# Attention followed by a top-2 mixture-of-experts feed-forward layer

A Trainium2 kernel in raw Bass, and a series of changes to it. Each change is traced through the code, then its result is given.

The kernel first runs attention batch by batch through `slots`, with the Sync, Pool, Scalar, Vector and Tensor queues working on neighbouring batches and passing data through SBUF, PSUM and DRAM scratch tensors. Routed rows are scattered to `zs`, and the Vector block then builds tables that assign row tiles to experts. Up to `T` tiles pass through the gated feed-forward part: the Tensor engine multiplies by weights held in the two halves of `W`, the Pool loads and splits expert weights, and results are stored to `ys`. At the end the expert rows of each batch are gathered from `ys`, added into `xres` and written to `out`. Explicit semaphores order every hand-over between the queues.

## The inputs

The reference program's inputs, by name, type and shape:

~~~text
x: float32 [16, 128, 512]
ctx_2048: float32 [16, 128, 512]
itok_B_779_1933: int32 [16]
L0_ffn_gate_w: float32 [8, 512]
L0_ffn_w1: float32 [8, 1024, 512]
L0_ffn_w2: float32 [8, 512, 1024]
L0_ffn_w3: float32 [8, 1024, 512]
~~~

## The kernel

This version passes the check below. Parts that the changes do not touch are left out, as marked.

~~~python
from contextlib import ExitStack
import numpy as np
import concourse.bass as bass
from concourse import mybir
ALU = mybir.AluOpType
ACT = mybir.ActivationFunctionType
F32 = mybir.dt.float32
BF16 = mybir.dt.bfloat16
I32 = mybir.dt.int32
U32 = mybir.dt.uint32
AX_X = mybir.AxisListType.X
P = 128
LOOP_FIRST, LOOP_LAST = 2, 6
LEAD = 4
ENGINE_STEPS = {"prep": 10, "keys": 4, "z": 4, "route_a": 6, "route_b": 5}
class Batch:
    def __init__(self, pair, parity, low, high):
        self.pair, self.parity = pair, parity
        self.low, self.high = low, high
    @property
    def n(self):
        return self.pair * 2 + self.parity
    def plus(self, k):
        p = self.parity + k
        return Batch(self.pair + p // 2, p % 2, self.low + k, self.high + k)
    def within(self, first, last):
        inside = first <= self.low and self.high <= last
        assert inside or self.high < first or self.low > last
        return inside
class Steps:
    def __init__(self, wait, sem, index, each):
        self.wait, self.sem, self.index, self.each, self.done = wait, sem, index, each, 0
    def step(self, instruction):
        self.done += 1
        instruction.then_inc(self.sem, 1)
        self.wait(self.sem, self.index * self.each + self.done)
    def end(self):
        assert self.done == self.each, (self.done, self.each)
def build(nc, x, ctx_kv, lengths, wpack, gate_t, out):
    B, HD, L = x.shape
    LK = ctx_kv.shape[2]
    H = 8
    DH = HD // H
    E, _, WLEN = wpack.shape
    D = L
    I = WLEN // (3 * D // P)
    KD, KI = D // P, I // P
    assert WLEN == KD * I * 2 + KI * D and HD == P and L == LK == 512
    SCALE = 1.0 / (64 ** 0.5 * float(np.log(20)))
    EPS = 1e-5
    TOK = B * P
    REG = TOK + P
    T = (2 * TOK + E * (P - 1)) // P
    SURE = 2 * TOK // P
    CH = 1024
    NCH = WLEN // CH
    CH2 = 2 * CH
    NCH2 = WLEN // CH2
    KROWS, MROW = 6 * DH, 6 * DH
    ROW = D + 2
    pd = nc.dram_tensor("parts_dram", [B, 2, P, 6, L], BF16, kind="Internal").ap()
    zs = nc.dram_tensor("slots_dram", [E * REG, ROW], F32, kind="Internal").ap()
    ys = nc.dram_tensor("expert_out_dram", [T * P, D], F32, kind="Internal").ap()
    sums_dram = nc.dram_tensor("sums_dram", [B, H, L], F32, kind="Internal").ap()
    recips_dram = nc.dram_tensor("recips_dram", [B, H, L], F32, kind="Internal").ap()
    maxima_dram = nc.dram_tensor("maxima_dram", [B, 2, H * L], BF16, kind="Internal").ap()
    with ExitStack() as cx:
        def sb(name, shape, dt):
            return cx.enter_context(nc.sbuf_tensor(name, shape, dt))
        def pb(name, shape, dt=F32):
            return cx.enter_context(nc.psum_tensor(name, shape, dt))
        def sem(name):
            return cx.enter_context(nc.semaphore(name))
        xres = sb("xres", [P, B, L], F32)
        W = sb("W", [P, 2 * 2 * WLEN], BF16)
# ... lines 76 to 85 left out
        U = sb("U", [P, 11264], F32)
# ... lines 87 to 148 left out
        rows_in = stage[:, :, :].rearrange("p a c -> p (a c)")
        xrow = rows_in[:, 0:2 * ROW].rearrange("p (b d) -> p b d", b=2)
        xb = rows_in[:, 1032:1544].bitcast(BF16).rearrange("p (s d) -> p s d", s=2)
        xT = U[:, 1024:2048].bitcast(BF16).rearrange("p (b s k t) -> p b s k t", b=2, s=2, k=KD)
        act_g = U[:, 2048:3072]
        hbuf = U[:, 3072:4096]
        hT = U[:, 4096:6144].bitcast(BF16).rearrange("p (b n s k t) -> p b n s k t", b=2, n=2, s=2, k=KI // 2)
        yb = U[:, 6144:7168].rearrange("p (b d) -> p b d", b=2)
        stage2 = U[:, 7168:11264].rearrange("p (b c) -> p b c", b=2)
        sc = [pb(f"scores{i}", [P, 512]) for i in range(2)]
        p1 = [pb(f"rows{i}", [P, 1024]) for i in range(2)]
        ob = pb("heads_out", [P, 512])
        misc = pb("misc", [P, 512])
        up = [[p1[0][:, 0:512], p1[1][:, 0:512]], [p1[0][:, 512:1024], p1[1][:, 512:1024]]]
        names = """setup numbered consts rows_set gate_in len_in ln_ready sb_ready table_chain
            prep_steps keys_steps first_keys first_scale first_steps z_steps route_a_steps route_b_steps queries_out keys_out
            sums_out rec_out m_out den_in rec_in m_in cv_in p1_ready p1_used scores_ready exp_done pv_done
            og_ready vt_ps vt_ready u_ready us_ready t_ready x1_ready x1_kept zt_ps zt_ready
            gate_ready gate_used mask_ready rank_ready rank_used idx_ready rec_ready st1_steps
            st2_steps st1_ready st2_ready prep_done z_ready mt_ready m_steps m_ready chunk_steps
            chunk2_steps w_ready tab_ready zero_out tiles_done x_hi x_lo up_ready silu_done h_ready
            h_hi h_lo yb_ready pool_held dve_held sp_held act_held out_done last_ready last_counted needs_ready row_gate margin_ready row_steps gate_steps row_read rows_zero zero_act
            attn_done cnt_ready zero_ready tables_done cv_zero table_prep""".split()
        S = {n: sem(n) for n in names}
        loads = [sem(f"loads{i}") for i in range(2)]
        st_in = [[sem(f"stack{i}{j}") for j in range(2)] for i in range(2)]
        slots_out = [sem(f"slots_out{i}") for i in range(2)]
        w_in = [sem(f"w_in{i}") for i in range(2)]
        w2_in = [sem(f"w2_in{i}") for i in range(2)]
        xrow_in = [sem(f"xrow_in{i}") for i in range(2)]
        xt_in = [sem(f"xt_in{i}") for i in range(2)]
        ht_in = [sem(f"ht_in{i}") for i in range(2)]
        y_out = [sem(f"y_out{i}") for i in range(2)]
        first_in = [sem(f"first_in{i}") for i in range(4)]
        second_in = [sem(f"second_in{i}") for i in range(4)]
        def slots(engine, body):
            for b in range(-3, 2 * LOOP_FIRST):
                body(Batch(b // 2, b % 2, b, b))
            with engine.Fori(LOOP_FIRST, LOOP_LAST) as i:
                for par in range(2):
                    body(Batch(i, par, 2 * LOOP_FIRST + par, 2 * LOOP_LAST - 2 + par))
            for b in range(2 * LOOP_LAST, B + 2):
                body(Batch(b // 2, b % 2, b, b))
        N_CONST = 9
        block = cx.enter_context(nc.Block())
        @block.sync
        def _(sp):
            sp.dma_start(len_i[:, :], lengths.partition_broadcast(P)).then_inc(S["len_in"], 16)
            sp.dma_start(gw[:, :, :], gate_t.rearrange("(k p) e -> p k e", p=P)).then_inc(S["gate_in"], 16)
            def reload(b, half_h):
                heads = slice(4 * half_h, 4 * half_h + 4)
                for n, stacked in enumerate((qs, ks)):
                    sp.dma_start(stacked[0:KROWS, b.parity, heads, :],
                                 pd[bass.ds(b.n, 1), n, 4 * DH * half_h:4 * DH * (half_h + 1)].rearrange(
                                     "o (h d) c q -> (o d c) h q", h=4)).then_inc(st_in[b.parity][half_h], 16)
            def store_parts(b, n):
                dst = pd[bass.ds(b.n, 1), n].rearrange("o p c q -> (o p) c q")
                src = parts[:, b.parity]
                for first, count, part in ((0, 3, 0), (3, 2, 1), (5, 1, 2)):
                    values = src[:, 0:count, :] if n == 0 else \
                        src[:, 3 + part:4 + part, :].to_broadcast([P, count, L])
                    sp.dma_start(dst[:, first:first + count, :], values).then_inc(S[("queries_out", "keys_out")[n]], 16)
            def slot(b):
# ... lines 212 to 232 left out
                        sp.dma_start(sums_dram[bass.ds(pv.n, 1), 4 * g:4 * g + 4].rearrange("o h q -> (o h) q"),
                                     og[16:113:32, g, :]).then_inc(S["sums_out"], 16)
                    sp.wait_ge(S["sums_out"], b.n * 32)
                    sp.dma_start(den[:, :], sums_dram[bass.ds(pv.n, 1)].rearrange("o h (p f) -> (o h p) f", f=32)) \
                        .then_inc(S["den_in"], 16)
                if ahead2:
                    sp.wait_ge(S["prep_done"], b.n + 3)
                    sp.nop().then_inc(S["sp_held"], 1)
                    store_parts(pbt, 0)
                    sp.wait_ge(S["keys_out"], b.n * 48 + 144)
                    sp.nop().then_inc(S["sp_held"], 1)
                    sp.wait_ge(S["queries_out"], b.n * 48 + 144)
                    sp.nop().then_inc(S["sp_held"], 1)
                    if b.within(0, B - 1):
                        sp.wait_ge(S["scores_ready"], b.n * 32 + 16)
                    reload(pbt, 0)
                if behind:
                    sp.wait_ge(S["rec_ready"], b.n)
                    sp.dma_start(recips_dram[bass.ds(pv.n, 1)].rearrange("o h (p f) -> (o h p) f", f=32),
                                 rden[:, :]).then_inc(S["rec_out"], 16)
                if behind:
                    sp.wait_ge(S["rec_out"], b.n * 16)
                    sp.nop().then_inc(S["sp_held"], 1)
                    if b.within(2, B):
                        sp.wait_ge(S["t_ready"], b.n - 1)
                        sp.nop().then_inc(S["sp_held"], 1)
                    sp.dma_start(rb[:, :], recips_dram[bass.ds(pv.n, 1)].rearrange("o h q -> (o h) q")
                                 .unsqueeze(1).to_broadcast([H, DH, L])).then_inc(S["rec_in"], 16)
                if nb.within(0, B - 1):
# ... lines 262 to 276 left out
            def load_row(t, par, later=True):
                if later:
                    sp.wait_ge(S["row_read"], t - 1)
                    sp.nop().then_inc(S["sp_held"], 1)
                r = sp.value_load(tab[0:1, 0, bass.ds(t, 1)], min_val=0, max_val=E * REG - P)
                sp.dma_start(xrow[:, par, :], zs[bass.ds(r, P), :]).then_inc(xrow_in[par], 16)
            def turn_x(t, par, first=False):
                sp.wait_ge(S["x_lo"], t + 1)
                if not first:
                    sp.wait_ge(S["up_ready"], t * 2 - 2)
                sp.nop().then_inc(S["sp_held"], 1)
                sp.dma_start_transpose(xT[:, par].rearrange("p s k t -> p (s k) t"),
                                       xb[:, :, :].rearrange("p s d -> p (s d)")).then_inc(xt_in[par], 16)
            def turn_h(t, par, first=False):
                for n in range(2):
                    sp.wait_ge(S["h_lo"], t * 2 + n + 1)
                    if not first and n == 0:
                        sp.nop().then_inc(S["sp_held"], 1)
                        sp.wait_ge(S["tiles_done"], t)
                    sp.nop().then_inc(S["sp_held"], 1)
                    sp.dma_start_transpose(hT[:, par, n].rearrange("p s k t -> p (s k) t"),
                                           hb[:, n].rearrange("p s i -> p (s i)")).then_inc(ht_in[n], 16)
            def store_tile(t, par):
                sp.wait_ge(S["yb_ready"], t + 1)
                sp.dma_start(ys[bass.ds(t * P, P), :], yb[:, par, :]).then_inc(y_out[par], 16)
            def step(t, par, first=False, x=True, row=True):
                turn_h(t, par, first)
                if x:
                    turn_x(t + 2, par)
                if row:
                    load_row(t + 4, par)
                if not first:
                    store_tile(t - 1, 1 - par)
            sp.dma_start(xrow[:, 0, :], zs[0:P, :]).then_inc(xrow_in[0], 16)
            turn_x(0, 0, first=True)
            sp.wait_ge(S["zero_out"], 16 * (1 + T - SURE + E // 2))
            sp.wait_ge(S["zero_act"], 16 * (E // 2))
            sp.wait_ge(S["tab_ready"], 1)
            load_row(1, 1, later=False)
            load_row(2, 0)
# ... lines 317 to 319 left out
            with sp.Fori(0, (T - 5) // 2) as i:
                step(i * 2 + 1, 1)
                step(i * 2 + 2, 0)
            step(T - 4, 1, row=False)
            step(T - 3, 0, row=False)
            step(T - 2, 1, x=False, row=False)
            step(T - 1, 0, x=False, row=False)
            store_tile(T - 1, 0)
            for b in range(B):
                sp.wait_ge(second_in[b % 4], b // 4 * 16 + 16)
                sp.dma_start(out[b:b + 1].rearrange("o p d -> p o d"), xres[:, b:b + 1, :]) \
                    .then_inc(S["out_done"], 16)
            sp.wait_ge(S["out_done"], 16 * B)
        @block.gpsimd
        def _(pool):
            g = nc.gpsimd
            def hold(semaphore, value):
                pool.wait_ge(semaphore, value)
                g.nop().then_inc(S["pool_held"], 1)
            c = S["consts"]
            g.memset(mhalf[:, :], -0.5).then_inc(c, 1)
            g.memset(zero[:, :], 0.0).then_inc(c, 1)
            hold(c, 2)
            def constants():
# ... lines 344 to 361 left out
                hold(c, N_CONST)
            def high_low(steps, dst_hi, dst_lo, src, tmp=None, moving=False):
                if moving:
                    steps.step(g.tensor_tensor(dst_hi, src, zero[:, :].to_broadcast(src.shape), ALU.add))
                else:
                    steps.step(g.tensor_scalar(dst_hi, src, 1.0, 0.0, ALU.mult, ALU.add))
                steps.step(g.tensor_tensor(tmp if tmp is not None else dst_lo, src, dst_hi, ALU.subtract))
            def split_chunk(n, n_pair, par):
                steps = Steps(hold, S["chunk_steps"], n, 2)
                hold(w_in[par], n_pair * 16 + 16)
                col = n * CH
                high_low(steps, W[:, bass.ds(col, CH)], W[:, bass.ds(col + WLEN, CH)], stage[:, par, :], moving=True)
                steps.end()
            def slot(b):
# ... lines 376 to 403 left out
                if b.within(1, 1):
                    for n in range(2):
                        pool.dma_start(stage[:, n, :], wpack[0, :, n * CH:(n + 1) * CH]).then_inc(w_in[n], 16)
                if b.within(2, 1 + NCH):
                    n = b.n - 2
# ... lines 409 to 412 left out
                    if b.within(1 + NCH, 1 + NCH):
                        g.nop().then_inc(S["w_ready"], 1)
                lb = b.plus(3)
                if lb.within(1, 1):
# ... lines 417 to 427 left out
                if pv2.within(0, B - 1):
                    hold(S["idx_ready"], b.n - 1)
                    g.tensor_copy(z[:, b.parity, D + 1:D + 2],
                                  experts2[:, bass.ds(pv2.n, 1), 0:1].rearrange("p o a -> p (o a)")) \
                        .then_inc(S["row_steps"], 1)
                    hold(S["row_steps"], b.n - 1)
                    hold(S["row_gate"], b.n - 1)
                    for a in range(2):
                        pool.indirect_dma_start(
                            out=zs[:, :], out_offset=bass.IndirectOffsetOnAxis(ap=idx[:, b.parity, a:a + 1], axis=0),
                            in_=z[:, b.parity, :], in_offset=None).then_inc(slots_out[b.parity], 16)
                if b.within(0, 0):
                    g.memset(z[:, 0, :], 0.0).then_inc(S["rows_zero"], 1)
                    hold(S["rows_zero"], 1)
                    pool.dma_start(zs[0:P, :], z[:, 0, :]).then_inc(S["zero_out"], 16)
                    for t in range(SURE, T):
                        pool.dma_start(ys[t * P:(t + 1) * P, :], z[:, 0, 0:D]).then_inc(S["zero_out"], 16)
                pv = b.plus(-1)
                if pv.within(0, B - 1):
                    hold(S["us_ready"], b.n)
                    hold(S["rec_in"], b.n * 16)
                    g.tensor_tensor(us[:, :], us[:, :], rb[:, :], ALU.mult).then_inc(S["t_ready"], 1)
                    hold(S["t_ready"], b.n)
                    xr = xres[:, bass.ds(pv.n, 1), :].rearrange("p o q -> p (o q)")
# ... lines 452 to 466 left out
            def expert(e, e_par):
                def load(ch):
                    pool.dma_start(stage2[:, ch % 2, :], wpack[bass.ds(e, 1), :, ch * CH2:(ch + 1) * CH2].rearrange(
                        "o p c -> p (o c)")).then_inc(w2_in[ch % 2], 16)
                for ch in range(2):
                    load(ch)
                for ch in range(NCH2):
                    steps = Steps(hold, S["chunk2_steps"], (e - 1) * NCH2 + ch, 2)
                    hold(w2_in[ch % 2], (e - 1) * (8 * NCH2) + (16 * (ch // 2) + 16))
                    col = e_par * half + ch * CH2
                    high_low(steps, W[:, col:col + CH2], W[:, col + WLEN:col + WLEN + CH2], stage2[:, ch % 2, :])
                    steps.end()
                    if ch + 2 < NCH2:
                        load(ch + 2)
                g.nop().then_inc(S["w_ready"], 1)
            hold(S["cv_zero"], 1)
            hold(S["zero_ready"], 1)
            for e in range(0, E, 2):
                r = pool.value_load(etab[0:1, 0, e:e + 1], min_val=0, max_val=E * REG - P)
                pool.dma_start(zs[bass.ds(r, P), :], cv[:, :]).then_inc(S["zero_out"], 16)
            hold(S["attn_done"], 1)
            hold(S["tables_done"], 1)
            for par in range(2):
                hold(xt_in[par], 16)
            expert(1, 1)
            with pool.Fori(1, E // 2) as i:
                for par in range(2):
                    e = i * 2 + par
                    last = pool.value_load(etab[0:1, 1, bass.ds(e - 2, 1)], min_val=1, max_val=T + 1)
                    hold(S["tiles_done"], last)
                    expert(e, par)
            hold(S["needs_ready"], 1)
            hold(S["x1_kept"], B)
            def add(b, a, landed):
                pool.indirect_dma_start(
                    out=xres[:, b, :], out_offset=None, in_=ys[:, :],
                    in_offset=bass.IndirectOffsetOnAxis(ap=fidx[:, b, a:a + 1], axis=0), compute_op=ALU.add) \
                    .then_inc(landed[b % 4], 16)
            def add_second(b):
                hold(first_in[b % 4], b // 4 * 16 + 16)
                add(b, 1, second_in)
            for b in range(B):
                for par in range(2):
                    stored = pool.value_load(btab[0:1, par, b:b + 1], min_val=16, max_val=16 * ((T + 1) // 2))
                    hold(y_out[par], stored)
                if b >= 4:
                    hold(second_in[b % 4], b // 4 * 16)
                add(b, 0, first_in)
                if b >= 2:
                    add_second(b - 2)
            add_second(B - 2)
            add_second(B - 1)
        @block.scalar
        def _(act):
            s = nc.scalar
            act.wait_ge(S["len_in"], 16)
            s.activation(len_f[:, :], len_i[:, :], ACT.Copy).then_inc(S["ln_ready"], 1)
            act.wait_ge(S["ln_ready"], 1)
            s.activation(sb_col[:, :], len_f[:, :], ACT.Ln).then_inc(S["ln_ready"], 1)
            def slot(b):
                nb, pv, pv2 = b.plus(1), b.plus(-1), b.plus(-2)
# ... lines 528 to 535 left out
                def exps(w, us_):
                    if not full:
                        return
                    for u in us_:
                        j, kk = u // 2, u % 2
                        if u == 0 and (w >= 2 or b.within(1, B - 1)):
                            act.wait_ge(S["pv_done"], b.n * 4 + (w - 1))
                        act.wait_ge(S["scores_ready"], b.n * 32 + (8 * w + u + 1))
                        s.activation(probs[:, w % 2, j, kk, :], sc[u % 2][:, :], ACT.Exp) \
                            .then_inc(S["exp_done"], 1)
                def take_out(bb, gr):
                    act.wait_ge(S["pv_done"], bb.n * 4 + 2 * gr + 2)
                    if bb.within(1, B - 1):
                        act.wait_ge(S["u_ready"], bb.n)
                        act.wait_ge(S["sums_out"], bb.n * 32)
                    s.activation(og[:, gr, :], ob[:, :], ACT.Copy).then_inc(S["og_ready"], 1)
# ... lines 552 to 567 left out
                if pv.within(0, B - 1):
                    act.wait_ge(S["u_ready"], b.n)
                    if pv.within(1, B - 1):
                        act.wait_ge(S["z_ready"], b.n - 1)
                        s.nop().then_inc(S["act_held"], 1)
                        act.wait_ge(S["x1_kept"], b.n - 1)
                    s.activation(us[:, :], misc[:, :], ACT.Copy).then_inc(S["us_ready"], 1)
                exps(1, range(4, 8))
                if pv2.within(0, B - 1):
                    act.wait_ge(S["margin_ready"], b.n - 1)
                    s.activation(z[:, b.parity, D:D + 1], margin[:, b.parity:b.parity + 1], ACT.Exp) \
                        .then_inc(S["row_gate"], 1)
                exps(2, range(6))
                if full:
# ... lines 582 to 585 left out
                if pv.within(0, B - 1):
                    act.wait_ge(S["x1_ready"], b.n)
                    s.activation(xres[:, bass.ds(pv.n, 1), :].rearrange("p o q -> p (o q)"), us[:, :], ACT.Copy) \
                        .then_inc(S["x1_kept"], 1)
            slots(act, slot)
            s.activation(len_f[:, 0:1], zero[:, :], ACT.Silu).then_inc(S["table_prep"], 1)
            act.wait_ge(S["cv_zero"], 1)
            act.wait_ge(S["zero_ready"], 1)
            for e in range(1, E, 2):
                r = act.value_load(etab[0:1, 0, e:e + 1], min_val=0, max_val=E * REG - P)
                act.dma_start(zs[bass.ds(r, P), :], cv[:, :]).then_inc(S["zero_act"], 16)
            def x_high(t, par, first=False):
                act.wait_ge(xrow_in[par], (t - par) * 8 + 16)
                if not first:
                    act.wait_ge(xt_in[1 - par], (t - 1 - (1 - par)) * 8 + 16)
                s.activation(xb[:, 0, :], xrow[:, par, 0:D], ACT.Copy).then_inc(S["x_hi"], 1)
            def tile(t, par, first=False, x=True):
                if not first:
                    act.wait_ge(S["h_ready"], t * 2)
                for n in range(2):
                    act.wait_ge(S["up_ready"], t * 2 + n + 1)
                    s.activation(act_g[:, n * 512:(n + 1) * 512], up[n][0], ACT.Silu).then_inc(S["silu_done"], 1)
                if x:
                    x_high(t + 2, par)
# ... lines 610 to 618 left out
        def _(dve):
# ... lines 620 to 635 left out
            def slot(b):
                nb, pv, pv2, ahead2 = b.plus(1), b.plus(-1), b.plus(-2), b.plus(2)
                def maxima(ks_):
                    for i in ks_:
                        k = (i + LEAD) % 16
                        bb = nb if i + LEAD < 16 else ahead2
                        if not bb.within(0, B - 1):
                            continue
                        if k == 0 and bb.within(2, B - 1):
                            dve.wait_ge(S["mt_ready"], bb.n - 1)
                        dve.wait_ge(S["p1_ready"], bb.n * 16 + (k + 1))
                        v.tensor_reduce(nm[:, bb.parity, 2 * k:2 * k + 2],
                                        p1[k % 2][:, :].rearrange("p (c k) -> p c k", c=2), AX_X, ALU.max,
                                        negate=True).then_inc(S["p1_used"], 1)
# ... lines 650 to 700 left out
                if routes:
                    row = rows[:, bass.ds(pv2.n, 1), :].rearrange("p o a -> p (o a)")
                    b_steps.step(v.tensor_reduce(row, place[:, 0:2, :], AX_X, ALU.add))
                    if b.within(4, B + 1):
                        dve.wait_ge(slots_out[pv2.parity], pv2.pair * 32)
                    v.nop().then_inc(S["dve_held"], 1)
                    b_steps.step(v.tensor_copy(idx[:, b.parity, :], row))
                    b_steps.end()
# ... lines 709 to 745 left out
                if pv.within(0, B - 1):
# ... lines 747 to 752 left out
                    if pv.within(1, B - 1):
                        dve.wait_ge(S["z_ready"], b.n - 1)
                    v.nop().then_inc(S["dve_held"], 1)
                    v.bn_aggr(mv2[:, :], st2[:, :]).then_inc(S["st2_ready"], 1)
                maxima(range(14, 15))
# ... lines 758 to 761 left out
            def take_y(t, par, early=False):
                dve.wait_ge(S["tiles_done"], t + 2)
                if not early:
                    dve.wait_ge(y_out[par], (t - par) * 8)
                v.tensor_scalar(yb[:, par, :], ob[:, :], gates[:, bass.ds(t, 1)], None, ALU.mult).then_inc(S["yb_ready"], 1)
            def x_low(t, par):
                dve.wait_ge(S["x_hi"], t + 1)
                v.tensor_tensor(xb[:, 1, :], xrow[:, par, 0:D], xb[:, 0, :], ALU.subtract).then_inc(S["x_lo"], 1)
            def row_gates(t, par):
                other, first = xrow[:, par, D:D + 1], xrow[:, par, D + 1:D + 2]
                own = gates[:, bass.ds(t, 1)]
                v.tensor_scalar(own, first, expt[:, bass.ds(t, 1)], other, ALU.is_equal, ALU.max) \
                    .then_inc(S["gate_steps"], 1)
                v.tensor_scalar(total[:, :], other, 1.0, None, ALU.add).then_inc(S["row_read"], 1)
                dve.wait_ge(S["row_read"], t + 1)
                v.nop().then_inc(S["dve_held"], 1)
                v.reciprocal(total[:, :], total[:, :]).then_inc(S["gate_steps"], 1)
                dve.wait_ge(S["gate_steps"], t * 3 + 2)
                v.nop().then_inc(S["dve_held"], 1)
                v.tensor_tensor(own, own, total[:, :], ALU.mult).then_inc(S["gate_steps"], 1)
                dve.wait_ge(S["gate_steps"], t * 3 + 3)
                v.nop().then_inc(S["dve_held"], 1)
            st = Steps(dve.wait_ge, S["table_chain"], 1, 7)
            link = st.step
            dve.wait_ge(S["pv_done"], 4 * B)
            chosen = experts2[:, :, :].rearrange("p b a -> p (b a)").unsqueeze(2)
            link(v.tensor_tensor(c3, numbers[:, :].unsqueeze(1).to_broadcast([P, 2 * B, E]),
                                 chosen.to_broadcast([P, 2 * B, E]), ALU.is_equal))
            link(v.tensor_tensor(last_b[:, :], c3[:, 0:2 * B:2, E - 1], c3[:, 1:2 * B:2, E - 1], ALU.add))
            v.nop().then_inc(S["last_ready"], 1)
            dve.wait_ge(S["cnt_ready"], 1)
            cnt = misc[:, 0:E]
# ... lines 794 to 814 left out
            link(v.tensor_scalar(tab[:, 3, :], tio[:, 0, :], cum[:, E - 1:E], None, ALU.is_le))
            v.nop().then_inc(S["tab_ready"], 1)
            link(v.tensor_tensor(tbase, cum, tiles, ALU.subtract))
            link(v.scalar_tensor_tensor(base, tbase, -float(P), first_rows[:, :], ALU.mult, ALU.add))
# ... lines 819 to 825 left out
            def tile(t, par, first=False, early=False, x=True):
                for n in range(2):
                    half_h = hbuf[:, n * 512:(n + 1) * 512]
                    dve.wait_ge(S["silu_done"], t * 2 + n + 1)
                    if not first:
                        dve.wait_ge(S["h_lo"], t * 2 + n - 1)
                    v.tensor_tensor(half_h, up[n][1], act_g[:, n * 512:(n + 1) * 512], ALU.mult) \
                        .then_inc(S["h_ready"], 1)
                    dve.wait_ge(S["h_ready"], t * 2 + n + 1)
                    if not first:
                        dve.wait_ge(ht_in[n], t * 16)
                    v.tensor_copy(hb[:, n, 0, :], half_h).then_inc(S["h_hi"], 1)
                    dve.wait_ge(S["h_hi"], t * 2 + n + 1)
                    v.tensor_tensor(hb[:, n, 1, :], half_h, hb[:, n, 0, :], ALU.subtract).then_inc(S["h_lo"], 1)
                if x:
                    x_low(t + 2, par)
                    row_gates(t + 2, par)
                if not first:
                    take_y(t - 1, 1 - par, early)
            def stores_needed():
                order = tio[:, 0, 0:B]
                dve.wait_ge(S["last_counted"], 1)
                link(v.tensor_tensor(until, order.unsqueeze(2).to_broadcast([P, B, B]),
                                     order.unsqueeze(1).to_broadcast([P, B, B]), ALU.is_ge))
                link(v.tensor_tensor(until, until, sc[0][:, 0:B].unsqueeze(1).to_broadcast([P, B, B]), ALU.mult))
                link(v.tensor_reduce(cum_b, until, AX_X, ALU.add))
                link(v.tensor_tensor(until, cum_b.unsqueeze(2).to_broadcast([P, B, B]),
                                     tio[:, 1, 0:B].unsqueeze(1).to_broadcast([P, B, B]), ALU.is_gt))
                link(v.tensor_reduce(need_b, until, AX_X, ALU.add))
                link(v.tensor_scalar(need_b, need_b, before_last[:, 0:1], None, ALU.add))
                link(v.tensor_copy(odd_i, need_b))
                link(v.tensor_scalar(odd_i, odd_i, 1, None, ALU.bitwise_and))
                link(v.tensor_copy(odd_b, odd_i))
                for par, op in enumerate((ALU.add, ALU.subtract)):
                    link(v.tensor_tensor(parts_b, need_b, odd_b, op))
                    link(v.tensor_scalar(btab[:, par, :], parts_b, 8.0, None, ALU.mult))
                v.nop().then_inc(S["needs_ready"], 1)
            x_low(1, 1)
            row_gates(0, 0)
            row_gates(1, 1)
            tile(0, 0, first=True)
            tile(1, 1, early=True)
            stores_needed()
            tile(2, 0, early=True)
            with dve.Fori(1, (T - 3) // 2) as i:
                tile(i * 2 + 1, 1)
                tile(i * 2 + 2, 0)
            tile(T - 2, 1, x=False)
            tile(T - 1, 0, x=False)
            take_y(T - 1, 0)
        @block.tensor
        def _(pe):
            m = nc.tensor
            pe.wait_ge(S["consts"], N_CONST)
            pe.wait_ge(S["gate_in"], 16)
            def slot(b):
                nb, pv, pv2 = b.plus(1), b.plus(-1), b.plus(-2)
                full, ahead = b.within(0, B - 1), nb.within(0, B - 1)
                behind = pv.within(0, B - 1)
                def rows_unit(i):
# ... lines 886 to 899 left out
                def score(w, u):
                    j, kk = u // 2, u % 2
                    h, kc = 4 * (w // 2) + j, 2 * (w % 2) + kk
                    if w == 0 and u == 0:
                        if b.within(0, 0):
                            pe.wait_ge(S["rows_set"], 4)
                        pe.wait_ge(S["m_in"], b.n * 16 + 16)
                    if w or u >= 2 or b.within(1, B - 1):
                        pe.wait_ge(S["exp_done"], b.n * 32 + (8 * w + u - 1))
                    m.matmul(sc[u % 2][:, :], ks[:, b.parity, h, kc * P:(kc + 1) * P], qs[:, b.parity, h, :],
                             start=True, stop=True).then_inc(S["scores_ready"], 1)
# ... lines 911 to 990 left out
            m.matmul(misc[:, 0:E], onesb[:, :], mask_sum[:, :], start=True, stop=True).then_inc(S["cnt_ready"], 1)
            pe.wait_ge(S["last_ready"], 1)
            m.matmul(sc[0][:, 0:B], onesb[:, :], last_b[:, :], start=True, stop=True).then_inc(S["last_counted"], 1)
            def split_products(bank, part_of, w_off, n_chunks, stride, col):
                for k in range(n_chunks):
                    for n, (s_part, w_part) in enumerate(((0, 0), (0, 1), (1, 0))):
                        at_w = w_off + (w_part * WLEN + col + k * stride)
                        ins = m.matmul(bank, part_of(s_part, k), W[:, bass.ds(at_w, 512)],
                                       start=(k == 0 and n == 0), stop=(k == n_chunks - 1 and n == 2))
                return ins
            def half_of(t):
                e = pe.value_load(tab[0:1, 1, bass.ds(t, 1)], min_val=0, max_val=1)
                return e * half
            def up_tile(t, par, first=False):
                if first:
                    off = 0
                    pe.wait_ge(S["w_ready"], 1)
                else:
                    ready = pe.value_load(tab[0:1, 2, bass.ds(t, 1)], min_val=1, max_val=E)
                    off = half_of(t)
                    pe.wait_ge(S["w_ready"], ready)
                pe.wait_ge(xt_in[par], (t - par) * 8 + 16)
                for n in range(2):
                    if not first:
                        pe.wait_ge(S["h_ready"], t * 2 - 1 + n)
                    for wn in range(2):
                        ins = split_products(up[n][wn], lambda s_part, k: xT[:, par, s_part, k, :], off, KD, I,
                                             wn * KD * I + n * 512)
                    ins.then_inc(S["up_ready"], 1)
            def down_tile(t, par, first=False):
                off = half_of(t)
                for n in range(2):
                    pe.wait_ge(ht_in[n], t * 16 + 16)
                if not first:
                    pe.wait_ge(S["yb_ready"], t)
                ins = split_products(ob[:, :], lambda s_part, k: hT[:, par, k // 4, s_part, k % 4, :], off, KI, D,
                                     2 * KD * I)
                ins.then_inc(S["tiles_done"], 1)
            def maybe_tile(t, par):
                before_needed = pe.value_load(tab[0:1, 3, bass.ds(t, 1)], min_val=0, max_val=1)
                needed = pe.value_load(tab[0:1, 3, bass.ds(t + 1, 1)], min_val=0, max_val=1)
                with pe.If(needed > 0):
                    up_tile(t, par)
                    down_tile(t - 1, 1 - par)
                with pe.Else():
                    pe.wait_ge(xt_in[par], (t - par) * 8 + 16)
                    pe.wait_ge(S["h_ready"], t * 2)
                    for n in range(2):
                        m.nop().then_inc(S["up_ready"], 1)
                    with pe.If(before_needed > 0):
                        down_tile(t - 1, 1 - par)
                    with pe.Else():
                        for n in range(2):
                            pe.wait_ge(ht_in[n], t * 16)
                        pe.wait_ge(S["yb_ready"], t - 1)
                        m.nop().then_inc(S["tiles_done"], 1)
                    pe.wait_ge(S["h_ready"], t * 2 + 2)
            up_tile(0, 0, first=True)
            pe.wait_ge(S["tab_ready"], 1)
            m.nop().then_inc(S["tiles_done"], 1)
            up_tile(1, 1)
            down_tile(0, 0, first=True)
            up_tile(2, 0)
            down_tile(1, 1)
            with pe.Fori(1, SURE // 2) as i:
                up_tile(i * 2 + 1, 1)
                down_tile(i * 2, 0)
                up_tile(i * 2 + 2, 0)
                down_tile(i * 2 + 1, 1)
            with pe.Fori(SURE // 2, (T - 1) // 2) as i:
                maybe_tile(i * 2 + 1, 1)
                maybe_tile(i * 2 + 2, 0)
            needed = pe.value_load(tab[0:1, 3, T:T + 1], min_val=0, max_val=1)
            with pe.If(needed > 0):
                down_tile(T - 1, 0)
            with pe.Else():
                for n in range(2):
                    pe.wait_ge(ht_in[n], T * 16)
                pe.wait_ge(S["yb_ready"], T - 1)
                m.nop().then_inc(S["tiles_done"], 1)
def kernel(x, ctx_2048, itok_B_779_1933, L0_ffn_gate_w, L0_ffn_w1, L0_ffn_w2, L0_ffn_w3):
    import concourse.bacc as _bacc
    from concourse.bass_utils import run_bass_kernel_spmd as _run
    def chunked(w):
        w = np.asarray(w)
        e, o, i = w.shape
        return w.transpose(0, 2, 1).reshape(e, i // P, P, o).transpose(0, 2, 1, 3).reshape(e, P, i // P * o)
    arrays = {
        "x_dram": np.ascontiguousarray(x),
        "ctx_dram": np.ascontiguousarray(ctx_2048),
        "lengths_dram": np.ascontiguousarray(itok_B_779_1933),
        "wpack_dram": np.ascontiguousarray(np.concatenate(
            [chunked(L0_ffn_w1), chunked(L0_ffn_w3), chunked(L0_ffn_w2)], axis=2)),
        "gate_dram": np.ascontiguousarray(np.asarray(L0_ffn_gate_w).T),
    }
    nc = _bacc.Bacc("TRN2", target_bir_lowering=False, num_devices=1)
    args = [nc.dram_tensor(n, a.shape, mybir.dt.from_np(a.dtype), kind="ExternalInput").ap() for n, a in arrays.items()]
    out = nc.dram_tensor("out_dram", arrays["x_dram"].shape, F32, kind="ExternalOutput").ap()
    build(nc, *args, out)
    r = _run(nc, [arrays], core_ids=[0])
    return r.results[0]["out_dram"]
~~~

## The check

Each version is built for the chip and then run in the instruction-level simulator with its race detector on. The run must end, and the outputs must be finite and agree with the reference within bounds. A version can fail by a data race (a PSUM bank conflict among them), a semaphore race, a deadlock, NaN or inf, wrong values, a read of memory that it has not written, or a refusal by the build. The simulator fills memory that was never written with NaN and refuses most reads of bytes that still belong to an earlier tile.

## Change 1, to the kernel above

~~~diff
--- before.py
+++ after.py
@@ -58,6 +58,7 @@
     NCH2 = WLEN // CH2
     KROWS, MROW = 6 * DH, 6 * DH
     ROW = D + 2
+    OWN = 6
     pd = nc.dram_tensor("parts_dram", [B, 2, P, 6, L], BF16, kind="Internal").ap()
     zs = nc.dram_tensor("slots_dram", [E * REG, ROW], F32, kind="Internal").ap()
     ys = nc.dram_tensor("expert_out_dram", [T * P, D], F32, kind="Internal").ap()
@@ -155,6 +156,8 @@
         hT = U[:, 4096:6144].bitcast(BF16).rearrange("p (b n s k t) -> p b n s k t", b=2, n=2, s=2, k=KI // 2)
         yb = U[:, 6144:7168].rearrange("p (b d) -> p b d", b=2)
         stage2 = U[:, 7168:11264].rearrange("p (b c) -> p b c", b=2)
+        in_w = W[:, 0:half].bitcast(F32).rearrange("p (b a d) -> p b a d", b=12, a=2)
+        in_u = U[:, 7168:11264].rearrange("p (b a d) -> p b a d", b=4, a=2)
         sc = [pb(f"scores{i}", [P, 512]) for i in range(2)]
         p1 = [pb(f"rows{i}", [P, 1024]) for i in range(2)]
         ob = pb("heads_out", [P, 512])
@@ -167,7 +170,7 @@
             gate_ready gate_used mask_ready rank_ready rank_used idx_ready rec_ready st1_steps
             st2_steps st1_ready st2_ready prep_done z_ready mt_ready m_steps m_ready chunk_steps
             chunk2_steps w_ready tab_ready zero_out tiles_done x_hi x_lo up_ready silu_done h_ready
-            h_hi h_lo yb_ready pool_held dve_held sp_held act_held out_done last_ready last_counted needs_ready row_gate margin_ready row_steps gate_steps row_read rows_zero zero_act
+            h_hi h_lo yb_ready pool_held dve_held sp_held act_held comb_steps comb_done own_steps own_done out_done last_ready last_counted needs_ready row_gate margin_ready row_steps gate_steps row_read rows_zero zero_act
             attn_done cnt_ready zero_ready tables_done cv_zero table_prep""".split()
         S = {n: sem(n) for n in names}
         loads = [sem(f"loads{i}") for i in range(2)]
@@ -179,8 +182,7 @@
         xt_in = [sem(f"xt_in{i}") for i in range(2)]
         ht_in = [sem(f"ht_in{i}") for i in range(2)]
         y_out = [sem(f"y_out{i}") for i in range(2)]
-        first_in = [sem(f"first_in{i}") for i in range(4)]
-        second_in = [sem(f"second_in{i}") for i in range(4)]
+        g_in = [sem(f"g_in{i}") for i in range(B)]
         def slots(engine, body):
             for b in range(-3, 2 * LOOP_FIRST):
                 body(Batch(b // 2, b % 2, b, b))
@@ -189,6 +191,8 @@
                     body(Batch(i, par, 2 * LOOP_FIRST + par, 2 * LOOP_LAST - 2 + par))
             for b in range(2 * LOOP_LAST, B + 2):
                 body(Batch(b // 2, b % 2, b, b))
+        def gathered(b):
+            return in_w[:, b] if b < 12 else in_u[:, b - 12]
         N_CONST = 9
         block = cx.enter_context(nc.Block())
         @block.sync
@@ -326,7 +330,10 @@
             step(T - 1, 0, x=False, row=False)
             store_tile(T - 1, 0)
             for b in range(B):
-                sp.wait_ge(second_in[b % 4], b // 4 * 16 + 16)
+                if b < OWN:
+                    sp.wait_ge(S["own_done"], b + 1)
+                else:
+                    sp.wait_ge(S["comb_done"], b - OWN + 1)
                 sp.dma_start(out[b:b + 1].rearrange("o p d -> p o d"), xres[:, b:b + 1, :]) \
                     .then_inc(S["out_done"], 16)
             sp.wait_ge(S["out_done"], 16 * B)
@@ -496,26 +503,28 @@
                     hold(S["tiles_done"], last)
                     expert(e, par)
             hold(S["needs_ready"], 1)
-            hold(S["x1_kept"], B)
-            def add(b, a, landed):
-                pool.indirect_dma_start(
-                    out=xres[:, b, :], out_offset=None, in_=ys[:, :],
-                    in_offset=bass.IndirectOffsetOnAxis(ap=fidx[:, b, a:a + 1], axis=0), compute_op=ALU.add) \
-                    .then_inc(landed[b % 4], 16)
-            def add_second(b):
-                hold(first_in[b % 4], b // 4 * 16 + 16)
-                add(b, 1, second_in)
-            for b in range(B):
+            def gather(b):
                 for par in range(2):
                     stored = pool.value_load(btab[0:1, par, b:b + 1], min_val=16, max_val=16 * ((T + 1) // 2))
                     hold(y_out[par], stored)
-                if b >= 4:
-                    hold(second_in[b % 4], b // 4 * 16)
-                add(b, 0, first_in)
-                if b >= 2:
-                    add_second(b - 2)
-            add_second(B - 2)
-            add_second(B - 1)
+                for a in range(2):
+                    pool.indirect_dma_start(
+                        out=gathered(b)[:, a, :], out_offset=None, in_=ys[:, :],
+                        in_offset=bass.IndirectOffsetOnAxis(ap=fidx[:, b, a:a + 1], axis=0)) \
+                        .then_inc(g_in[b], 16)
+            def combine(b):
+                hold(g_in[b], 32)
+                if b == 0:
+                    hold(S["x1_kept"], B)
+                g.tensor_tensor(xres[:, b, :], xres[:, b, :], gathered(b)[:, 0, :], ALU.add) \
+                    .then_inc(S["own_steps"], 1)
+                hold(S["own_steps"], b + 1)
+                g.tensor_tensor(xres[:, b, :], xres[:, b, :], gathered(b)[:, 1, :], ALU.add) \
+                    .then_inc(S["own_done"], 1)
+            for b in range(B):
+                gather(b)
+                if 2 <= b < OWN + 2:
+                    combine(b - 2)
         @block.scalar
         def _(act):
             s = nc.scalar
@@ -860,12 +869,12 @@
                     link(v.tensor_tensor(parts_b, need_b, odd_b, op))
                     link(v.tensor_scalar(btab[:, par, :], parts_b, 8.0, None, ALU.mult))
                 v.nop().then_inc(S["needs_ready"], 1)
+            stores_needed()
             x_low(1, 1)
             row_gates(0, 0)
             row_gates(1, 1)
             tile(0, 0, first=True)
             tile(1, 1, early=True)
-            stores_needed()
             tile(2, 0, early=True)
             with dve.Fori(1, (T - 3) // 2) as i:
                 tile(i * 2 + 1, 1)
@@ -873,6 +882,14 @@
             tile(T - 2, 1, x=False)
             tile(T - 1, 0, x=False)
             take_y(T - 1, 0)
+            dve.wait_ge(S["x1_kept"], B)
+            for b in range(OWN, B):
+                dve.wait_ge(g_in[b], 32)
+                v.tensor_tensor(xres[:, b, :], xres[:, b, :], gathered(b)[:, 0, :], ALU.add) \
+                    .then_inc(S["comb_steps"], 1)
+                dve.wait_ge(S["comb_steps"], b - OWN + 1)
+                v.tensor_tensor(xres[:, b, :], xres[:, b, :], gathered(b)[:, 1, :], ALU.add) \
+                    .then_inc(S["comb_done"], 1)
         @block.tensor
         def _(pe):
             m = nc.tensor
~~~

The accumulating gathers into `xres` become plain gathers into parts of `W` and `U` followed by adds split between `combine` and the Vector block, and `stores_needed()` moves ahead of the first tile. Two things are to be checked: whether all reads of `W[:, 0:half]` and `stage2` finish before `gather` overwrites them, and whether `stores_needed()` has its inputs and scratch free at its new place.

`pool.Fori(1, E // 2)` ends with parity 1, so expert `E - 1` lies in `W` from column `half` upward. `need_b` first counts that expert's tiles needed up to each batch, because `last_b` sums column `E - 1`, and then adds `before_last[:, 0:1]`. The holds on `y_out` in `gather` thereby cover all tiles of the earlier experts. A store follows `yb_ready`, which follows `tiles_done`, and matmuls complete in program order, as the Trainium skill states in "TensorE: Matmul & The Clock Gate". Reads below `half` have ended. `stage2` is read by Pool steps, each held on `chunk2_steps` before `gather` is reached.

`stores_needed()` waits for `last_counted`, which the Tensor engine raises before `up_tile(0, 0, first=True)` and for which, past `cnt_ready`, it waits only for the earlier `last_ready`. The bodies it now precedes write `xb`, `gates`, `total`, `hbuf`, `hb` and `yb`, none of them named among its operands, and every `link` waits for its own step.

Each `g_in[b]` receives 2 x 16 = 32. `own_done` reaches 6 and `comb_done` reaches 10, the counts the output loop awaits.

Verdict: it passes the check.

Result: the version passed the check.

## Change 2, on top of change 1

~~~diff
--- before.py
+++ after.py
@@ -787,7 +787,7 @@
                 v.reciprocal(total[:, :], total[:, :]).then_inc(S["gate_steps"], 1)
                 dve.wait_ge(S["gate_steps"], t * 3 + 2)
                 v.nop().then_inc(S["dve_held"], 1)
-                v.tensor_tensor(own, own, total[:, :], ALU.mult).then_inc(S["gate_steps"], 1)
+                v.tensor_scalar(own, own, total[:, 0:1], None, ALU.mult).then_inc(S["gate_steps"], 1)
                 dve.wait_ge(S["gate_steps"], t * 3 + 3)
                 v.nop().then_inc(S["dve_held"], 1)
             st = Steps(dve.wait_ge, S["table_chain"], 1, 7)
@@ -1051,17 +1051,15 @@
                     down_tile(t - 1, 1 - par)
                 with pe.Else():
                     pe.wait_ge(xt_in[par], (t - par) * 8 + 16)
-                    pe.wait_ge(S["h_ready"], t * 2)
+                    pe.wait_ge(S["h_lo"], t * 2)
                     for n in range(2):
                         m.nop().then_inc(S["up_ready"], 1)
                     with pe.If(before_needed > 0):
                         down_tile(t - 1, 1 - par)
                     with pe.Else():
-                        for n in range(2):
-                            pe.wait_ge(ht_in[n], t * 16)
                         pe.wait_ge(S["yb_ready"], t - 1)
                         m.nop().then_inc(S["tiles_done"], 1)
-                    pe.wait_ge(S["h_ready"], t * 2 + 2)
+                    pe.wait_ge(S["h_lo"], t * 2 + 2)
             up_tile(0, 0, first=True)
             pe.wait_ge(S["tab_ready"], 1)
             m.nop().then_inc(S["tiles_done"], 1)
@@ -1081,8 +1079,6 @@
             with pe.If(needed > 0):
                 down_tile(T - 1, 0)
             with pe.Else():
-                for n in range(2):
-                    pe.wait_ge(ht_in[n], T * 16)
                 pe.wait_ge(S["yb_ready"], T - 1)
                 m.nop().then_inc(S["tiles_done"], 1)
 def kernel(x, ctx_2048, itok_B_779_1933, L0_ffn_gate_w, L0_ffn_w1, L0_ffn_w2, L0_ffn_w3):
~~~

The final product in `row_gates` takes `total` as a per-partition scalar, and the `Else` paths on the Tensor engine drop their `ht_in` waits and wait on `h_lo` instead of `h_ready`. Two things are to be checked: whether successive transposes into the same part of `hT` stay ordered through the remaining waits, and whether every `h_lo` count waited for is reachable before the engine's later increments.

`turn_h(t, par)` writes `hT[:, par, n]`, which `turn_h(t - 2, par)` wrote before. For tile t the Vector block waits for `ht_in[n]` at `t * 16`, the full count of tiles 0 to t - 1, before it writes `hb[:, n, 0, :]`. It raises `h_lo` afterwards, and `turn_h` waits for `h_lo` at `t * 2 + n + 1`. The earlier transpose has therefore landed without any Tensor engine wait. A tile that is multiplied keeps the `ht_in` waits in `down_tile`. The last transposes end below column 6144 of `U`, and the gathers use columns from 7168.

On entry to `maybe_tile(t, par)`, `up_ready` is 2t and `tiles_done` is t. A count of 2t on `h_lo` needs `turn_h(t - 2)`, wanting `tiles_done` at t - 2, and `take_y(t - 3)`, wanting t - 1. It also implies `h_ready` at 2t. After the nops `up_ready` is 2t + 2. A count of 2t + 2 on `h_lo` then needs `turn_h(t - 1)`, wanting t - 1, and `take_y(t - 2)`, wanting t. Both are already there. In `row_gates` the product still follows the wait for `t * 3 + 2` on `gate_steps`.

Verdict: it passes the check.

Result: the version passed the check.

## Change 3, on top of change 1

~~~diff
--- before.py
+++ after.py
@@ -182,7 +182,7 @@
         xt_in = [sem(f"xt_in{i}") for i in range(2)]
         ht_in = [sem(f"ht_in{i}") for i in range(2)]
         y_out = [sem(f"y_out{i}") for i in range(2)]
-        g_in = [sem(f"g_in{i}") for i in range(B)]
+        g_in = [sem(f"g_in{i}") for i in range(8)]
         def slots(engine, body):
             for b in range(-3, 2 * LOOP_FIRST):
                 body(Batch(b // 2, b % 2, b, b))
@@ -511,9 +511,9 @@
                     pool.indirect_dma_start(
                         out=gathered(b)[:, a, :], out_offset=None, in_=ys[:, :],
                         in_offset=bass.IndirectOffsetOnAxis(ap=fidx[:, b, a:a + 1], axis=0)) \
-                        .then_inc(g_in[b], 16)
+                        .then_inc(g_in[b % 8], 16)
             def combine(b):
-                hold(g_in[b], 32)
+                hold(g_in[b % 8], b // 8 * 32 + 32)
                 if b == 0:
                     hold(S["x1_kept"], B)
                 g.tensor_tensor(xres[:, b, :], xres[:, b, :], gathered(b)[:, 0, :], ALU.add) \
@@ -787,7 +787,7 @@
                 v.reciprocal(total[:, :], total[:, :]).then_inc(S["gate_steps"], 1)
                 dve.wait_ge(S["gate_steps"], t * 3 + 2)
                 v.nop().then_inc(S["dve_held"], 1)
-                v.tensor_tensor(own, own, total[:, :], ALU.mult).then_inc(S["gate_steps"], 1)
+                v.tensor_scalar(own, own, total[:, 0:1], None, ALU.mult).then_inc(S["gate_steps"], 1)
                 dve.wait_ge(S["gate_steps"], t * 3 + 3)
                 v.nop().then_inc(S["dve_held"], 1)
             st = Steps(dve.wait_ge, S["table_chain"], 1, 7)
@@ -884,7 +884,7 @@
             take_y(T - 1, 0)
             dve.wait_ge(S["x1_kept"], B)
             for b in range(OWN, B):
-                dve.wait_ge(g_in[b], 32)
+                dve.wait_ge(g_in[b % 8], b // 8 * 32 + 32)
                 v.tensor_tensor(xres[:, b, :], xres[:, b, :], gathered(b)[:, 0, :], ALU.add) \
                     .then_inc(S["comb_steps"], 1)
                 dve.wait_ge(S["comb_steps"], b - OWN + 1)
~~~

The gathers share eight `g_in` semaphores, batches `b` and `b + 8` counting on the same one, and `row_gates` takes `total` as a per-partition scalar. Two things are to be checked: whether each awaited count on `g_in[b % 8]` can be reached only once both gathers of batch `b` have landed, and whether `gate_steps` orders the reciprocal before the read of `total`.

`gather(6)` raises `g_in[6]` by 16 twice, to 32, and `gather(14)` raises the same semaphore to 64. For batches 0 to 5 the Pool runs `combine` before it issues `gather(8)`, so its own `hold` for 32 comes before any second use. Batches 6 and 7 are combined on the Vector engine, after all its tiles. Between `gather(6)` and `gather(14)` the Pool waits only for `y_out`, for `g_in[4]` and `g_in[5]` at 32, and for `own_steps`, never for `g_in[6]` or `comb_done`.

All four gathers can therefore be in flight together. The Trainium skill's "DMA: Bandwidth & Descriptors" says that each of 16 engines posts its own +1, and that early completions of a later DMA can fill an earlier one's count. The Vector wait for 32 on `g_in[6]` can pass while rows of `gathered(6)` are missing, on a chip too. Batch 7 has the same fault and is met next. The waits for 64 need all four gathers.

`gate_steps` counts the reciprocal as `t * 3 + 2`, which is awaited before `total` is read, so that place holds.

Verdict: it fails with a semaphore race.

Result: the version failed with a semaphore race.

~~~text
SemaphoreRace: DVE (I-5767) waits for semaphore $222 g_in6 >= 32, which can be met by Pool (I-2779) (incremented it to 16), Pool (I-2782) (incremented it to 32) and also by Pool (I-3015) (incremented it to 48), Pool (I-3018) (incremented it to 64): on hardware the wait may pass after either.
~~~
